# A change to a kernel

A Trainium2 kernel in raw Bass. Each change is traced through the code before it is run; then its result is given, and at the end why.

## The inputs

From the reference program:

~~~python
kernel_name = 'mk_macaron_d2_jaxref_r8_35ed95'
~~~

The reference program's inputs, by name, type and shape:

~~~text
L0_attn_x: float32 [8, 256, 256]
L0_attn_w_qkv: float32 [256, 768]
L0_attn_w_proj: float32 [256, 256]
L0_ffn_w1: float32 [1024, 256]
L0_ffn_b1: float32 [1024]
L0_ffn_w2: float32 [256, 1024]
L0_ffn_b2: float32 [256]
L1_attn_w_qkv: float32 [256, 768]
L1_attn_w_g: float32 [256, 256]
L1_attn_w_proj: float32 [256, 256]
L1_attn_gn_weight: float32 [256]
L1_attn_gn_bias: float32 [256]
L1_ffn_gate_w: float32 [626, 256]
L1_ffn_gate_b: float32 [626]
L1_ffn_vector_pool: float32 [625, 33, 256]
~~~

## The kernel

This version passes the check below. Parts that the changes do not touch are left out, as marked.

~~~python
from contextlib import ExitStack
import concourse.bass as bass
import numpy as np
from concourse import mybir
P = 128
NB, T, D = 8, 256, 256
H, HD = 16, 16
F = 1024
NV, NL, LAYER = 625, 33, 16
KT = D // P
TT = T // P
FT = F // P
# ... lines 13 to 28 left out
RADD = bass.bass_isa.ReduceOp.add
# ... lines 30 to 36 left out
UPDATE_OF = {("ffn", 0): 0, ("output", 0): 1, ("ffn", 1): 2, ("gate", 0): 3, ("output", 1): 4, ("gate", 1): 5}
# ... lines 38 to 75 left out
def macaron_kernel(nc, a, out, schedule=SCHEDULE):
    ctx = ExitStack()
    with ctx:
# ... lines 79 to 208 left out
        def wait(eng, s, value):
            if not (isinstance(value, int) and value <= 0):
# ... lines 211 to 228 left out
        def following(b):
            return not isinstance(b, int) or b + 1 < NB
        def present(b):
            return not isinstance(b, int) or b < NB
        def preceding(b):
            return not isinstance(b, int) or b >= 1
# ... lines 235 to 245 left out
        def _(sp):
# ... lines 247 to 283 left out
            last = UPDATE_OF[schedule[-1]]
            out_d = out.rearrange("b (j p) d -> p (b j) d", p=P)
            with sp.Fori(0, NB) as b:
                wait(sp, x_ready, b + (last * NB + 1))
# ... lines 288 to 290 left out
        def _(pe):
# ... lines 292 to 301 left out
            def ffn(r):
                l, u = NORM_OF["ffn", r], UPDATE_OF["ffn", r]
                def up(b, p):
# ... lines 305 to 307 left out
                    for q in range(FT // 2):
                        if r == 0 and isinstance(b, int) and b == 0:
# ... lines 310 to 317 left out
                def down(b, p):
                    n = b + r * NB
                    wait(pe, x_ready, b + u * NB)
                    for q in range(2):
                        if r == 0 and isinstance(b, int) and b == 0:
# ... lines 323 to 332 left out
                def step(b, p, h):
                    if present(b):
# ... lines 335 to 339 left out
                    if preceding(b):
                        down(b - 1, 1 - p)
                pipeline(pe, step)
            def project(r):
# ... lines 344 to 379 left out
                def step(b, p, h):
                    if present(b):
# ... lines 382 to 384 left out
                    if preceding(b):
                        stacks(b - 1, 1 - p)
                    if present(b):
                        if r == 0:
                            if isinstance(b, int) and b == 0:
# ... lines 390 to 425 left out
            def attend():
                copies = [0]
                def own(b):
                    if isinstance(b, int):
# ... lines 430 to 466 left out
                def step(b, p, h):
# ... lines 468 to 477 left out
                    if present(b):
                        unit(0)
                    if preceding(b):
                        values(b - 1, 1 - p, 3, 0)
                    if present(b):
# ... lines 483 to 485 left out
                    if preceding(b):
                        turn_heads(b - 1, 1 - p, 0, (0,))
                    if present(b):
# ... lines 489 to 493 left out
                    if preceding(b):
                        turn_heads(b - 1, 1 - p, 0, (1,))
                    if present(b):
# ... lines 497 to 505 left out
            def retain():
# ... lines 507 to 522 left out
                def step(b, p, h):
                    if present(b):
                        scores_T(b, p, 0)
                    if preceding(b):
                        weigh(b - 1, 1 - p, 3)
                    if present(b):
                        scores_T(b, p, 1)
                    if preceding(b):
                        turn_heads(b - 1, 1 - p, 1, (0,))
                    if present(b):
                        weigh(b, p, 0)
                        scores_T(b, p, 2)
                    if preceding(b):
                        turn_heads(b - 1, 1 - p, 1, (1,))
                    if present(b):
# ... lines 538 to 541 left out
            def output(r):
# ... lines 543 to 552 left out
                def step(b, p, h):
                    if following(b):
                        turn_out(b + 1, 1 - p)
                    if present(b):
                        wait(pe, oT_ready, b + (r * NB + 1))
                        if isinstance(b, int) and b == NB - 1:
# ... lines 559 to 566 left out
            def gate(r):
# ... lines 568 to 573 left out
                def step(b, p, h):
                    if present(b):
# ... lines 576 to 608 left out
        def _(act):
# ... lines 610 to 619 left out
            def ffn(r):
# ... lines 621 to 632 left out
                def step(b, p, h):
                    if present(b):
# ... lines 635 to 640 left out
            def project(r):
# ... lines 642 to 663 left out
                def step(b, p, h):
                    if following(b):
                        keep_turned(b + (l * NB + 1), 1 - p)
                    if preceding(b):
                        stacks(b - 1)
                    if present(b):
# ... lines 670 to 686 left out
            def attend():
# ... lines 688 to 697 left out
                def step(b, p, h):
                    if present(b):
                        exps(b, 0)
                    if preceding(b):
                        keep_heads(b - 1, 1 - p, 3, 0)
                    if present(b):
# ... lines 704 to 711 left out
                    if present(b):
                        exps(b, 3, (1,))
                pipeline(act, step)
            def retain():
# ... lines 716 to 725 left out
                def step(b, p, h):
                    if present(b):
                        past(b, 0)
                    if preceding(b):
                        keep_heads(b - 1, 1 - p, 3, 1)
                    if present(b):
                        past(b, 1)
                        keep_heads(b, p, 0, 1)
                    if preceding(b):
                        square(b - 1, 1 - p, 0)
                    if present(b):
                        past(b, 2)
                        keep_heads(b, p, 1, 1)
                    if preceding(b):
                        square(b - 1, 1 - p, 1)
                    if present(b):
                        past(b, 3)
                        keep_heads(b, p, 2, 1)
                    if preceding(b):
# ... lines 745 to 747 left out
            def output(r):
# ... lines 749 to 752 left out
                def step(b, p, h):
                    if following(b):
                        keep_out(b + 1, 1 - p)
                    elif present(b):
                        keep_next("output", r)
                pipeline(act, step)
            def gate(r):
# ... lines 760 to 767 left out
                def step(b, p, h):
                    if present(b):
                        n = b + r * NB
                        for j in range(TT):
# ... lines 772 to 777 left out
                            if j == 0 and preceding(b):
# ... lines 779 to 806 left out
        def _(dve):
# ... lines 808 to 819 left out
            def quantize(w, t, dst, done):
                link(V.tensor_scalar(t, w, sc(13), None, ALU.is_gt))
                link(V.scalar_tensor_tensor(out=t, in0=w, scalar=sc(14), in1=t, op0=ALU.is_lt, op1=ALU.subtract))
                link(V.tensor_tensor(t, w, t, ALU.add))
# ... lines 824 to 830 left out
            def first_setup(low):
# ... lines 832 to 841 left out
                link(V.tensor_scalar(sc(15), sc(16), float(D), None, ALU.add))
# ... lines 843 to 852 left out
            def gate_bias_parts():
# ... lines 854 to 859 left out
                for i in (1, 2):
                    ins = V.scalar_tensor_tensor(out=gateb[:], in0=gbhi[:, i, :], scalar=ident[:, i:i + 1], in1=gateb[:],
                                                 op0=ALU.mult, op1=ALU.add)
# ... lines 863 to 865 left out
            def attention_setup(r):
                dve.wait_ge((in_att, in_att1)[r], 16 * 4)
                V.tensor_reduce(sc(22), wqkv[:, :, 0:2 * D], AX.XY, ALU.max, apply_absolute_value=True).then_inc(maxed, 1)
                for k in range(KT):
                    V.tensor_scalar(wrot[:, k, 0:2 * D:2], wqkv[:, k, 1:2 * D:2], -1.0, None, ALU.mult)
                    V.tensor_copy(wrot[:, k, 1:2 * D:2], wqkv[:, k, 0:2 * D:2])
                dve.wait_ge(spread, 4 + r)
                link(V.tensor_scalar(sc(24), sc(23), 1e-30, None, ALU.max))
                power_below(sc(25), sc(24))
                link(V.reciprocal(sc(26), sc(25)))
                link(V.tensor_scalar(sc(27), sc(26), QK_SCALE[r], None, ALU.mult))
                link(V.tensor_scalar(sc(28), sc(25), 1.0 / QK_SCALE[r], None, ALU.mult))
                link(V.scalar_tensor_tensor(out=sc(S_SCALE[r]), in0=sc(28), scalar=HD ** -0.5, in1=sc(28), op0=ALU.mult, op1=ALU.mult))
                t = table[:]
                V.tensor_scalar(t, t, sc(27), None, ALU.mult).then_inc(att_scaled, 1)
            def moments(l, b, p, free=None):
                n = b + l * NB
                if l == 0:
                    if isinstance(b, int) and b == 0:
                        dve.wait_ge(in_first, 16)
                    else:
                        dve.wait_ge(in_rest, 16)
                else:
                    wait(dve, x_ready, b + ((l - 1) * NB + 1))
                for j in range(TT):
                    V.bn_stats(stats[:, p, j, :], x[:, tile(b, j), :]).then_inc(norm_step, 1)
                wait_apart(dve, norm_step, n * 4 + 2)
                if free is not None:
                    wait_apart(dve, top_step, free)
                for j in range(TT):
                    V.bn_aggr(mv[:, p, j, :], stats[:, p, j, :]).then_inc(norm_step, 1)
                wait(dve, norm_step, n * 4 + 4)
                V.tensor_scalar(ve[:, p, :], mv[:, p, :, 1], LN_EPS, None, ALU.add).then_inc(var_ready, 1)
            def normalise(l, b, p):
                n = b + l * NB
                wait(dve, rstd_ready, n + 1)
                wait(dve, turned, n - 1)
                for j in range(TT):
                    m = V.tensor_scalar(xn[:, p, j, :], x[:, tile(b, j), :], mv[:, p, j, 0:1], rstd[:, p, j:j + 1],
                                        ALU.subtract, ALU.mult)
                m.then_inc(xn_ready, 1)
            def norm(l, b, p):
                moments(l, b, p)
                normalise(l, b, p)
            def norm_next(name, r):
                for _, l in next_norm(name, r):
                    norm(l, 0, 0)
            def ffn(r):
                l = NORM_OF["ffn", r]
                def low(b, p):
                    wait(dve, xT_ready, b + (l * NB + 1))
                    V.scalar_tensor_tensor(out=xl[:, p], in0=tr_bank, scalar=XN_SCALE, in1=xh[:, p],
                                           op0=ALU.mult, op1=ALU.subtract).then_inc(xl_ready, 1)
                def zero(b):
                    V.tensor_copy(kst[:].rearrange("p (b n) -> p b n", b=NB)[:, bass.ds(b, 1), :],
                                  sc(ZERO).unsqueeze(1).to_broadcast([P, 1, PAIRS * T])).then_inc(zeroed, 1)
                def gelu_low(b, p):
                    n = b + r * NB
                    wait(dve, y_done, n - 1)
                    for q in range(2):
                        wait(dve, hh_done, n * 2 + (q + 1))
                        fs = slice(FT // 2 * q, FT // 2 * (q + 1))
                        V.scalar_tensor_tensor(out=hl[:, p, fs, :], in0=hf[:, p, fs, :], scalar=sc(H_SCALE), in1=hh[:, p, fs, :],
                                               op0=ALU.mult, op1=ALU.subtract).then_inc(hl_done, 1)
                def add(b):
                    n = b + r * NB
                    wait(dve, y_done, n + 1)
                    wait(dve, bias_added, n + 1)
                    for j in range(TT):
                        xj = x[:, tile(b, j), :]
                        m = V.scalar_tensor_tensor(out=xj, in0=bank(5 + j)[:, 0:D].unsqueeze(1), scalar=sc(Y_SCALE), in1=xj,
                                                   op0=ALU.mult, op1=ALU.add)
                    m.then_inc(x_ready, 1)
                if r == 0:
                    first_setup(lambda: low(0, 0))
                else:
                    low(0, 0)
                def step(b, p, h):
                    if following(b):
                        norm(l, b + 1, 1 - p)
                        low(b + 1, 1 - p)
                    if r == 0 and isinstance(b, int) and b == 0:
# ... lines 948 to 963 stand in the diff
                if r == 0:
                    dve.wait_ge(zeroed, NB + 1)
                def multiply(b):
                    n = b + r * NB
                    wait(dve, rl_ready, n)
                    for i, (dst, table) in enumerate(((turn1, 0), (turn2, 1)) * 2):
                        which = i // 2
                        wait(dve, projected, n * 4 + (i + 1))
                        V.tensor_tensor(dst[:, which], bank(1 + i, KT, T), tables[:, table, which], ALU.mult).then_inc(multiplied, 1)
                def low(b, p):
                    n = b + r * NB
                    wait(dve, rh_ready, n + 1)
                    V.tensor_tensor(rl[:, p], turn1, rh[:, p], ALU.subtract).then_inc(rl_ready, 1)
                def stacks(b):
                    n = b + r * NB
                    for s in range(4, 8):
                        pair = 2 * (s % 4)
                        wait(dve, picked, n * 8 + (s + 1))
                        V.tensor_copy(kstack[64:P, bass.ds(b, 1), pair:pair + 2, 1, :], bank(6 + s % 2, 2, T)[64:P]).then_inc(stacked_dve, 1)
                def step(b, p, h):
                    if following(b):
                        norm(l, b + 1, 1 - p)
                    if present(b):
                        multiply(b)
                    if preceding(b):
                        stacks(b - 1)
                    if present(b):
                        low(b, p)
                pipeline(dve, step)
            def attend():
                def maxima(b, p, lo, hi):
                    for s in range(lo, hi):
                        j, pair = s // PAIRS, s % PAIRS
                        wait(dve, s_done, b * 16 + (s + 1))
                        V.tensor_reduce(mx[:, p, j, 2 * pair:2 * pair + 2], bank(s % 2, 2, T), AX.X, ALU.max).then_inc(max_done, 1)
                def max_parts(b, p):
                    wait(dve, max_done, b * 16 + 16)
                    V.tensor_copy(mparts[:, p, :, 0, :], mx[:, p]).then_inc(m_step, 1)
                    wait(dve, m_step, b * 3 + 1)
                    V.tensor_tensor(mrest, mx[:, p], mparts[:, p, :, 0, :], ALU.subtract).then_inc(m_step, 1)
                    wait(dve, m_step, b * 3 + 2)
                    V.tensor_copy(mparts[:, p, :, 1, :], mrest).then_inc(m_step, 1)
                    wait(dve, m_step, b * 3 + 3)
                    V.tensor_tensor(mparts[:, p, :, 2, :], mrest, mparts[:, p, :, 1, :], ALU.subtract).then_inc(m_ready, 1)
                def divide(b, tile_of):
                    for j in tile_of:
                        wait(dve, o_turned, b * 2 + (j + 1))
                        heads = bank(7, H, 32)
                        V.reciprocal(recip.unsqueeze(2), heads[:, :, HD:HD + 1]).then_inc(recip_done, 1)
                        wait(dve, recip_done, b * 2 + (j + 1))
                        V.tensor_tensor(vout[:, tile(b, j), :].rearrange("p a (h d) -> p (a h) d", h=H), heads[:, :, 0:HD],
                                        recip.unsqueeze(2).to_broadcast([P, H, HD]), ALU.mult).then_inc(normed, 1)
                maxima(0, 0, 0, 16)
                max_parts(0, 0)
                def step(b, p, h):
                    if following(b):
                        maxima(b + 1, 1 - p, 0, 8)
                    if preceding(b):
                        divide(b - 1, (0,))
                    if following(b):
                        maxima(b + 1, 1 - p, 8, 14)
                    if preceding(b):
                        divide(b - 1, (1,))
                    if following(b):
                        maxima(b + 1, 1 - p, 14, 16)
                        max_parts(b + 1, 1 - p)
                pipeline(dve, step)
            def retain():
                def mask(b, q):
                    for i, j in ((0, 0), (2, 1)):
                        wait(dve, rs_done, b * 12 + (3 * q + i + 1))
                        if j == 0:
                            wait(dve, pv_done, b * QUADS + (NB * QUADS + q - 1))
                        V.tensor_tensor(probs[:, q % 2, j, :, 0:P], bank(3 * (q % 2) + i, 4, P),
                                        causal.unsqueeze(1).to_broadcast([P, 4, P]), ALU.mult).then_inc(masked, 1)
                def centre(b, p, j):
                    wait(dve, o_turned, b * 2 + (2 * NB + j + 1))
                    heads = bank(7, H, 32)[:, :, 0:HD]
                    V.tensor_reduce(gsum[:, j], heads, AX.X, ALU.add).then_inc(centre_step, 1)
                    wait(dve, centre_step, b * 12 + (2 * j + 1))
                    V.tensor_scalar(gneg[:, j], gsum[:, j], -1.0 / HD, None, ALU.mult).then_inc(centre_step, 1)
                    wait(dve, centre_step, b * 12 + (2 * j + 2))
                    V.tensor_tensor(yc[:, p, j], heads, gneg[:, j].unsqueeze(2).to_broadcast([P, H, HD]), ALU.add).then_inc(centred, 1)
                def variance(b):
                    for j in range(TT):
                        wait(dve, squared, b * 2 + (j + 1))
                        V.tensor_reduce(gvar[:, j], ysq[:, j], AX.X, ALU.add).then_inc(centre_step, 1)
                    wait(dve, centre_step, b * 12 + 6)
                    V.tensor_scalar(gve, gvar, 1.0 / HD, LN_EPS, ALU.mult, ALU.add).then_inc(centre_step, 1)
                def scale(b, p):
# ... lines 1054 to 1060 left out
                    V.tensor_scalar(gfix, gfix, -0.5, 1.5, ALU.mult, ALU.add).then_inc(centre_step, 1)
# ... lines 1062 to 1068 left out
                def step(b, p, h):
                    if present(b):
                        mask(b, 0)
                        mask(b, 1)
                    if preceding(b):
                        centre(b - 1, 1 - p, 0)
                    if present(b):
                        mask(b, 2)
                    if preceding(b):
                        centre(b - 1, 1 - p, 1)
                    if present(b):
                        mask(b, 3)
                    if preceding(b):
# ... lines 1082 to 1085 left out
            def output(r):
# ... lines 1087 to 1097 left out
                def step(b, p, h):
                    if not isinstance(b, int) or b + 2 < NB:
# ... lines 1100 to 1103 left out
                    if present(b):
                        wait(dve, out_done, b + (r * NB + 1))
                        xb = x[:, tiles(b), :]
                        V.tensor_tensor(xb, bank(1 + p, TT, D), xb, ALU.add).then_inc(x_ready, 1)
                pipeline_by_two(dve, step)
            def gate(r):
# ... lines 1110 to 1122 left out
                def choose(b, p):
# ... lines 1124 to 1127 left out
                    wait(dve, top_step, n * 7 + 6)
                    V.tensor_scalar(keep[:, p, 1, :], keep[:, p, 0, :], -1.0, 0.5, ALU.mult, ALU.add)
                    V.tensor_tensor(kept_by[:], saved[:, 1, :], keep[:, p, 0, :], ALU.mult).then_inc(top_step, 1)
                    wait(dve, top_step, n * 7 + 7)
                    V.tensor_scalar(kept_scale[:, p, :], kept_by[:], 1.0, None, ALU.add)
                    V.scalar_tensor_tensor(out=kept_shift[:, p, :], in0=saved[:, 0, :], scalar=-1.0, in1=kept_by[:],
                                           op0=ALU.mult, op1=ALU.mult).then_inc(keep_ready, 1)
                def add(b, p, h):
                    n = b + r * NB
                    wait(dve, keep_added, n + 1)
                    wait(dve, gathered[p], (h + (r * (NB // 2) + 1)) * (16 * TT))
                    for j in range(TT):
                        xj = x[:, tile(b, j), :]
                        m = V.scalar_tensor_tensor(out=xj, in0=repl[:, p, j, :].unsqueeze(1), scalar=keep[:, p, 1, j:j + 1], in1=xj,
                                                   op0=ALU.mult, op1=ALU.add)
                    m.then_inc(x_ready, 1)
                norm(l, 1, 1)
                def step(b, p, h):
                    more = not isinstance(b, int) or b + 2 < NB
                    if present(b):
                        save(b, p)
                        if more:
                            moments(l, b + 2, p, (b + r * NB) * 7 + 1)
                        best(b, p, 0)
                        if more:
                            normalise(l, b + 2, p)
                        best(b, p, 1)
                        choose(b, p)
                    else:
                        norm_next("gate", r)
                    if preceding(b):
                        add(b - 1, 1 - p, h - 1 if p == 0 else h)
                pipeline_by_two(dve, step)
            dve.wait_ge(in_ident, 16)
            V.tensor_copy(identb[:], ident[:]).then_inc(constants_set, 1)
            norm(0, 0, 0)
            for name, r in schedule:
                if name == "ffn":
                    ffn(r)
                elif name == "project":
                    project(r)
                elif name == "attend":
                    attend()
                elif name == "retain":
                    retain()
                elif name == "output":
                    output(r)
                else:
                    gate(r)
        @block.gpsimd
        def _(pool):
            G = nc.gpsimd
            def root(n, p):
                wait(pool, var_ready, n + 1)
                G.tensor_tensor(rstd[:, p, :], ve[:, p, :], powers[:], ALU.pow).then_inc(rstd_ready, 1)
            def root_next(name, r):
                for _, l in next_norm(name, r):
                    root(l * NB, 0)
            def ffn(r):
                l = NORM_OF["ffn", r]
                def gelu_high(b, p):
                    n = b + r * NB
                    wait(pool, y_done, n - 1)
                    for q in range(2):
                        wait_apart(pool, gelu_done, n * 4 + (2 * q + 2))
                        fs = slice(FT // 2 * q, FT // 2 * (q + 1))
                        G.tensor_scalar(hh[:, p, fs, :], hf[:, p, fs, :], sc(H_SCALE), 1.0, ALU.mult, ALU.mult).then_inc(hh_done, 1)
                def bias(b):
                    n = b + r * NB
                    wait(pool, xn_ready, b + (l * NB + 1))
                    xb = x[:, tiles(b), :]
                    G.tensor_tensor(xb, xb, b2h[:].unsqueeze(1).to_broadcast([P, TT, D]), ALU.add).then_inc(bias_added, 1)
                if r == 0:
                    setup()
                def step(b, p, h):
                    if following(b):
                        root(b + (l * NB + 1), 1 - p)
                    if r == 0 and isinstance(b, int) and b == 0:
                        late_setup()
                        pool.wait_ge(scales_set, 1)
# ... lines 1208 to 1216 stand in the diff
                for i in range(2):
                    pool.wait_ge(abs_summed, i + 1)
                    G.partition_all_reduce(sc(20 + i), sc(8 + i), P, RADD).then_inc(spread, 1)
                pool.wait_ge(maxed, 1)
                G.partition_all_reduce(sc(16), sc(10), P, RMAX).then_inc(spread, 1)
            def late_setup():
                G.memset(vaug[:].rearrange("p a b c d -> p (a b c d)"), 1.0)
                G.memset(mT[:].rearrange("p a b -> p (a b)"), 0.0).then_inc(zeroed, 1)
            def spread_max(r):
                pool.wait_ge(maxed, 2 + r)
                G.partition_all_reduce(sc(23), sc(22), P, RMAX).then_inc(spread, 1)
            def project(r):
                l = NORM_OF["project", r]
                def step(b, p, h):
                    if following(b):
                        root(b + (l * NB + 1), 1 - p)
                    if present(b):
                        n = b + r * NB
                        wait(pool, multiplied, n * 4 + 4)
                        G.tensor_tensor(turn1, turn1, turn2, ALU.add).then_inc(roped, 1)
                pipeline(pool, step)
            def augment(b, p, r):
                n = b + r * NB
                wait(pool, pv_done, n * QUADS - QUADS)
                wait(pool, vg_kept, (b + 1) if r == 0 else (b * 2 + (NB + 1)))
                G.tensor_copy(vaug[:, p, :, :, 0:HD].rearrange("p j h d -> p (j h) d"),
                              vout[:, tiles(b), :].rearrange("p j (h d) -> p (j h) d", h=H)).then_inc(vaug_ready, 1)
            def attend():
                augment(0, 0, 0)
                def step(b, p, h):
                    if following(b):
                        augment(b + 1, 1 - p, 0)
                pipeline(pool, step)
            def retain():
                def gating(b, p):
                    y = yc[:, p].rearrange("p j h d -> p j (h d)")
                    def for_both(w):
                        return w.unsqueeze(1).to_broadcast([P, TT, D])
                    wait(pool, scaled, b + 1)
                    G.tensor_tensor(y, y, for_both(gnw), ALU.mult).then_inc(gate_step, 1)
                    wait(pool, gate_step, b * 2 + 1)
                    G.tensor_tensor(y, y, for_both(gnb), ALU.add).then_inc(gate_step, 1)
                    wait_apart(pool, gate_step, b * 2 + 2)
                    G.tensor_tensor(vout[:, tiles(b), :], y, silug[:, tiles(b), :], ALU.mult).then_inc(gated, 1)
                augment(0, 0, 1)
                pool.wait_ge(in_gn, 48)
                def step(b, p, h):
                    if following(b):
                        augment(b + 1, 1 - p, 1)
                    if preceding(b):
                        gating(b - 1, 1 - p)
                pipeline(pool, step)
            def gate(r):
                l, u = NORM_OF["gate", r], UPDATE_OF["gate", r]
                def gather(b, p):
                    n = b + r * NB
                    wait(pool, x_ready, b + (u * NB - 1))
                    wait_apart(pool, index_ready, n + 1)
                    for j in range(TT):
                        G.indirect_dma_start(out=repl[:, p, j, :], out_offset=None, in_=a["rows"],
                                             in_offset=bass.IndirectOffsetOnAxis(ap=safe[:, p, j, :], axis=0)).then_inc(gathered[p], 16)
                root(l * NB + 1, 1)
                def step(b, p, h):
                    if not isinstance(b, int) or b + 2 < NB:
                        root(b + (l * NB + 2), p)
                    if present(b):
                        gather(b, p)
                    else:
                        root_next("gate", r)
                pipeline_by_two(pool, step)
            G.memset(powers[:], -0.5).then_inc(setup_pool, 1)
            pool.wait_ge(setup_pool, 1)
            root(0, 0)
            for name, r in schedule:
                if name == "ffn":
                    ffn(r)
                elif name == "project":
                    project(r)
                elif name == "attend":
                    attend()
# ... lines 1297 to 1324 left out
~~~

## The check

Each version is built for the chip and then run in the instruction-level simulator with its race detector on. The run must end, and the outputs must be finite and agree with the reference within bounds. A version can fail by a data race, a semaphore race, a deadlock, NaN or inf, wrong values, a read of memory that it has not written, or a refusal by the build. The simulator fills memory that was never written with NaN and refuses most reads of bytes that still belong to an earlier tile.

## Change 1, to the kernel above

~~~diff
--- before.py
+++ after.py
@@ -948,16 +948,17 @@
                         second_setup()
                     if present(b):
                         gelu_low(b, p)
-                    else:
+                    last = isinstance(b, int) and b == NB - 1
+                    if last:
                         norm_next("ffn", r)
+                    if preceding(b):
+                        add(b - 1)
+                    if last:
+                        attention_setup(r)
                     if r == 0 and preceding(b):
                         zero(b - 1)
-                    if isinstance(b, int) and b == NB - 1:
-                        attention_setup(r)
-                    if r == 1 and not present(b):
+                    if r == 1 and last:
                         gate_bias_parts()
-                    if preceding(b):
-                        add(b - 1)
                 pipeline(dve, step)
             def project(r):
                 l = NORM_OF["project", r]
@@ -1208,9 +1209,8 @@
                     if present(b):
                         gelu_high(b, p)
                         bias(b)
-                    else:
+                    if isinstance(b, int) and b == NB - 1:
                         root_next("ffn", r)
-                    if isinstance(b, int) and b == NB - 1:
                         spread_max(r)
                 pipeline(pool, step)
             def setup():
~~~

### Trace

1. Hunks in order.
- DVE `ffn`, `step`: `norm_next("ffn", r)` moves from the b = 8 step to the b = 7 step (stats, mv, ve, rstd, xn; norm_step, var_ready, xn_ready).
- `add(b - 1)` moves ahead of `attention_setup(r)` and `zero(b - 1)` (x, banks 5 and 6; x_ready).
- `attention_setup(r)` stays at b = 7 but follows `norm_next` and `add(6)`. `gate_bias_parts()` moves from b = 8 to b = 7.
- Pool `ffn`, `step`: `root_next` moves from b = 8 to b = 7, ahead of `spread_max(r)`.

2. DVE order before, from step 7: gelu_low(7), zero(6), attention_setup, add(6); step 8: norm_next, zero(7), gate_bias_parts, add(7). After: gelu_low(7), norm_next, add(6), attention_setup, zero(6), gate_bias_parts; step 8: add(7), zero(7). With r = 0 the zero calls exist, with r = 1 the gate bias does. The old code already tested for integer b = NB - 1, so the `last` branch is reached.

3. Is the x read by the early norm final? Both next norms use block 0. `moments` waits `x_ready` at `b + ((l - 1) * NB + 1)`: 1 for l = 1, 17 for l = 3. Assuming the norm and update numbers follow their apparent order, that is add(0) of this ffn, issued in step 1. The add(6) that now follows writes block 6 only, and Pool's bias(7) writes block 7. Block 0 is not touched by either.

4. Is xn slot 0 free? Block 6 was its last user. `wait(dve, turned, n - 1)` with n = l*8 asks that blocks 0 to 6 of the ffn be turned. In addition, step 6's `low(7)` waited xT_ready for all eight blocks. The overwrite is ordered by the wait inside `normalise`.

5. Small norm buffers, slot 0. Block 6 read ve on Pool and rstd on DVE. normalise(6) had waited `rstd_ready` for root(6), so rewriting ve is ordered. Pool rewrites rstd only after var_ready n + 1, reached after the new moments with their norm_step waits, as with any two norms two blocks apart. norm_step stays continuous: four increments per norm, in unchanged norm order.

6. Can DVE and Pool lock each other? DVE in norm_next waits rstd_ready l*8 + 1. Pool must pass gelu_high(7), bias(7), then root. gelu_low(7), earlier on DVE, already waited both hh_done counts of block 7, so gelu_high(7) is done. bias(7) waits xn_ready for block 7, signalled in DVE step 6. root waits var_ready, signalled by `moments` before DVE blocks. The root therefore arrives.

7. Next pair: Pool's spread_max waits `maxed` 2 + r, incremented in attention_setup; DVE then waits `spread` 4 + r. Both queues now have norm/root first, then maximum/spread. Had only one queue been swapped there would be a cycle; both were. add(6) between them waits y_done 7 and bias_added 7: PE's down(6) needs hl of block 6 and add(5), both earlier on DVE; bias(6) is earlier on Pool.

8. Is add(7) or down(7) starved? down(7) waits x_ready u*8 + 7, given by add(6), and hl of block 7, given by gelu_low(7). Neither waits on something behind add(7). The y banks 5 and 6 are guarded by `wait(pe, x_ready, b + u * NB)`, so add's position leaves PSUM reuse ordered.

9. gate_bias_parts has its head left out. The DVE instructions in front of it, for r = 1, are the same set as before: through norm_next, add(6) and attention_setup, with add(7) still behind. Any signal from DVE that it could depend on has therefore been given as before. Its printed operands, gateb, gbhi and ident, are not those of attention_setup's printed lines, which use wqkv, wrot, table and sc.

10. zero moves behind add and, at b = 7, attention_setup. It writes kst block b - 1 from sc(ZERO); the total stays eight from DVE plus one from Pool, and `dve.wait_ge(zeroed, NB + 1)` awaits the sum. attention_setup's printed writes are sc 22 to 28 and S_SCALE; power_below and the numbers are left out. Later writes by zero cannot outrun earlier readers more than before.

11. New same-engine neighbours: norm_next then add(6) share no bytes (xn slot 0 against x block 6); add(6) then attention_setup share none in print. The Trainium skill's VectorE page warns that the drain does not protect a same-engine read after write; the dependent pairs inside each helper keep their own waits or `link`.

12. Weighing: the riskiest access is the early write of xn slot 0 with its rstd handshake, closed by `wait(dve, turned, n - 1)` and by root_next moving to the same step ahead of spread_max. No fault was found on printed lines; the forecast is a pass, with residual doubt in the left-out helpers.

Verdict before the run: it passes the check (chance of passing: 88 in 100).

### Result

The version passed the check.

## Why change 1 passed

A near version deadlocked:

~~~text
DeadlockException: Deadlock detected!
simulate(): machine quiescent with 12 timeline(s) still parked — deadlock:
  Core 0: PL waits for DVE, DVE waits for PL.
  The program has branches, so an instruction said to be still to come may never run.
  Core 0: PL is stuck at I-9983 (PartitionAllReduce, kernel.py:1228): maxed (Sem124) is 1 and must be >= 2. DVE I-7375 (TensorReduce, kernel.py:868) would add 1, but comes 6 instructions after I-7367, where DVE is stuck; 1 more instruction would add to it.
[cut]
~~~

From that version to this one:

~~~diff
--- before.py
+++ after.py
@@ -1210,7 +1210,6 @@
                         gelu_high(b, p)
                         bias(b)
-                    else:
+                    if isinstance(b, int) and b == NB - 1:
                         root_next("ffn", r)
-                    if isinstance(b, int) and b == NB - 1:
                         spread_max(r)
                 pipeline(pool, step)
~~~

The likeliest place to break was the pair of handshakes at b = 7. On DVE `norm_next` now runs before `attention_setup(r)`. The first stops in `normalise` at `wait(dve, rstd_ready, n + 1)`, which only Pool's `root` can meet. The second raises `maxed`, which Pool's `spread_max` needs at `pool.wait_ge(maxed, 2 + r)`. Each queue runs its waits in program order, so both queues must take the two exchanges in one order. Pool's new guard `if isinstance(b, int) and b == NB - 1:` runs `root_next("ffn", r)` before `spread_max(r)`, as DVE now does.

The near version kept `root_next` under `else:`, at b = 8, behind `spread_max` at b = 7. Its message shows this: Pool is stuck at I-9983 with `maxed` 1 against 2, so r = 0. The missing increment is I-7375, a TensorReduce behind I-7367, where DVE is stuck. I-7367's semaphore is not printed; likely it is the `rstd_ready` wait. The older kernel had both exchanges in the other order on both queues. The rule comes from the code, and the message confirms it. The passing run is a simulator run; the chip was not run.

The trace in hindsight. The forecast was right. Step 7 decided it: it set `maxed` against `spread` and the norm's root, and said that swapping one queue alone gives a cycle, which the near version shows for DVE swapped alone. The reverse, Pool swapped alone, was not run. Step 6 shows that nothing ahead of `root` on Pool lacks a DVE signal. Step 10 is false in one detail: the printed lines of `attention_setup` also write `wrot` and `table`, and sc(23) is written by Pool's `spread_max`; the verdict does not turn on it. Step 3 assumed the norm numbers in `NORM_OF`; step 9 rested on the left-out head of `gate_bias_parts`, and step 10 on left-out `power_below` and scale numbers. The pass settles these doubts for the simulator.

To carry over. When one engine's order of two handshakes with another engine is swapped, list the waits and increments on both queues and check that the partner takes them in the same new order.
